# A change to a kernel

A Trainium2 kernel in raw Bass. Each change is traced through the code before it is run; then its result is given, and at the end why.

## The inputs

The reference program's inputs, by name, type and shape:

~~~text
x: float32 [3125, 128]
src: int32 [100000]
dst: int32 [100000]
edge_attr_16: float32 [100000, 16]
edge_attr_6: float32 [100000, 6]
L0_gnn_W: float32 [128, 128]
L0_gnn_a: float32 [4, 80]
L1_gnn_W_neigh: float32 [128, 128]
L1_gnn_b_neigh: float32 [128]
L1_gnn_W_self: float32 [128, 128]
L1_gnn_b_self: float32 [128]
L2_gnn_Wg: float32 [128, 128]
L2_gnn_Ws: float32 [128, 128]
L2_gnn_bg: float32 [128]
L2_gnn_W1: float32 [128, 512]
L2_gnn_b1: float32 [512]
L2_gnn_W2: float32 [512, 512]
L2_gnn_b2: float32 [512]
L2_gnn_W3: float32 [512, 128]
L2_gnn_b3: float32 [128]
L3_gnn_W: float32 [128, 128]
L3_gnn_b: float32 [128]
L3_gnn_We: float32 [6, 128]
L3_gnn_be: float32 [128]
~~~

## The kernel

This version passes the check below. Parts that the changes do not touch are left out, as marked.

~~~python
import concourse.bass as bass
from concourse import mybir
from contextlib import ExitStack
FP32 = mybir.dt.float32
BF16 = mybir.dt.bfloat16
FP16 = mybir.dt.float16
I32 = mybir.dt.int32
ALU = mybir.AluOpType
ACT = mybir.ActivationFunctionType
AX = mybir.AxisListType.X
ds = bass.ds
N = 3125
E = 100000
F = 128
# ... lines 15 to 18 left out
TS = 96
NT = -(-N // TS)
LAST = N - TS * (NT - 1)
NPAD = NT * TS
EP, EC = 125, 800
# ... lines 24 to 36 stand in the diff
E6C = 3 * EF3
OCOL = TS + E6C
HCOL = 64
FAR = 20000.0
# ... lines 41 to 47 left out
class Steps:
    def __init__(self, eng, sem):
        self.eng, self.sem, self.n, self.at = eng, sem, 0, 0
    def done(self, ins):
        ins.then_inc(self.sem, 1)
        self.n += 1
    def wait(self):
        self.eng.wait_ge(self.sem, self.at + self.n)
    def __call__(self, ins):
        self.done(ins)
        self.wait()
def gnn_stack(nc, x, src, dst, ea16, ea6, W0, a0, Wn, bn, Wsf, bs, Wg, Ws, bg, W1, b1, W2, b2, W3, b3, W4, b4, We, be, out):
    ctx = ExitStack()
    with ctx:
        def sb(name, shape, dt=FP32):
            return ctx.enter_context(nc.sbuf_tensor(name, shape, dt))
        def sem(name):
            return ctx.enter_context(nc.semaphore(name))
# ... lines 66 to 68 left out
        records = dram("records", [CH * NC, W])
        counts = dram("counts", [NT, TS, DW], FP16)
        arenaA = sb("arenaA", [128, NC * W])
        arenaB = sb("arenaB", [128, EC * W])
        arenaC = sb("arenaC", [128, 6 * EC + 500])
        ident = sb("ident", [128, 128])
        identb = sb("identb", [128, 128], BF16)
        ones = sb("ones", [128, 128])
# ... lines 77 to 85 stand in the diff
        xT, esum = arenaD[:, 0:NPAD], arenaD[:, NPAD:2 * NPAD]
        w0s = sb("w0s", [F, F])
        w0T = sb("w0T", [F, F])
        ablk = sb("ablk", [F, 2 * HEADS])
        edgeblk = sb("edgeblk", [128, 8 * HEADS])
# ... lines 91 to 93 left out
        wgs = sb("wgs", [F, 2, F])
        w4s = sb("w4s", [F, F])
        wext = sb("wext", [128, F])
        brow1 = sb("brow1", [2, F])
        brow3 = sb("brow3", [1, F])
# ... lines 99 to 107 stand in the diff
        smalls = sb("smalls", [128, 2, 48])
        ea16s = arenaA[0:EP, 0:EC * EF0]
        rec = arenaB[0:EP, :].rearrange("p (c w) -> p c w", w=W)
# ... lines 111 to 118 stand in the diff
        HE = EC // 2 * EF3
        ysflat = ys[:, :, :].rearrange("p t f -> p (t f)")
        e6h = [ysflat[0:EP, 0:HE], esum[0:EP, 0:HE]]
        TP = 3
        TT = NT // TP
        tpiece = ysflat[0:TS, HE:HE + TT * TW].rearrange("p (t w) -> p t w", w=TW)
        SP_ = 24
# ... lines 126 to 138 stand in the diff
        zerow = arenaC[:, 6 * EC - BANK:6 * EC]
        lut = arenaD[0:TS, 2 * NPAD - NC * 6:2 * NPAD].bitcast(BF16).rearrange("p (c h) -> p c h", h=12)
        o = 0
        stat = arenaC[:, o:o + UN * GR * 64].bitcast(BF16).rearrange("p (s f) -> p s f", f=128); o += UN * GR * 64
        statf = arenaC[:, o:o + UN * GR * TS].rearrange("p (s f) -> p s f", f=TS); o += UN * GR * TS
# ... lines 144 to 158 left out
        BW = BT * TS
# ... lines 160 to 163 left out
        acc = [ctx.enter_context(nc.psum_tensor(f"acc{b}", [128, BANK], FP32)) for b in range(8)]
        psT = acc[7][0:TS, 0:256].bitcast(BF16).rearrange("p (j e) -> p j e", j=GR)
        psS = acc[7][:, 256:256 + GR * HEADS * 3]
        ld_ends, ld_x, ld_e16, ld_e6, ld_w, ld_w2, ld_w3 = (
            sem(n) for n in ("ld_ends", "ld_x", "ld_e16", "ld_e6", "ld_w", "ld_w2", "ld_w3"))
        pool_step, pool_passed, consts, sent_done, e6_split = (sem(n) for n in ("pool_step", "pool_passed", "consts", "sent_done", "e6_split"))
        prep_in, prep_out = sem("prep_in"), sem("prep_out")
        piece_ready, piece_done = sem("piece_ready"), sem("piece_done")
        ein_ready, eT_in, eT_out, el_in, el_out = (sem(n) for n in ("ein_ready", "eT_in", "eT_out", "el_in", "el_out"))
        dve_step, act_step, act_passed = sem("dve_step"), sem("act_step"), sem("act_passed")
        totals_ready, prefix_in, rank_done = (sem(n) for n in ("totals_ready", "prefix_in", "rank_done"))
        maps_ready, recs_in = sem("maps_ready"), sem("recs_in")
        scattered = [sem(f"scattered{h}") for h in range(2)]
# ... lines 177 to 185 stand in the diff
        xh_ready, halves_ready, xT_in, xT_ready = (sem(n) for n in ("xh_ready", "halves_ready", "xT_in", "xT_ready"))
        tile_used, neigh_out, deg_in, deg_out = (sem(n) for n in ("tile_used", "neigh_out", "deg_in", "deg_out"))
        blk_ready, blk_used, out_done = sem("blk_ready"), sem("blk_used"), sem("out_done")
        mlp_in, mlp_out = sem("mlp_in"), sem("mlp_out")
        TURNS = NG // UN
        block = ctx.enter_context(nc.Block())
        @block.sync
        def _(sp):
            for lo, hi in ((0, 112), (112, EP)):
                sp.dma_start(srci[lo:hi, :], src.rearrange("(p c) -> p c", p=EP)[lo:hi, :]).then_inc(ld_ends, 16)
                sp.dma_start(dsti[lo:hi, :], dst.rearrange("(p c) -> p c", p=EP)[lo:hi, :]).then_inc(ld_ends, 16)
            sp.wait_ge(consts, 1)
            sp.dma_start(xs[0:TS, 0:NT - 1, :], x[0:TS * (NT - 1), :].rearrange("(t p) f -> p t f", p=TS)).then_inc(ld_x, 16)
            sp.dma_start(xs[0:LAST, NT - 1, :], x[TS * (NT - 1):N, :]).then_inc(ld_x, 16)
            sp.dma_start(w0s[:, :], W0).then_inc(ld_w, 16)
# ... lines 201 to 204 left out
            for j in range(8):
                sp.dma_start(edgeblk[EF0 * j:EF0 * j + EF0, HEADS * j:HEADS * j + HEADS],
                             a0[:, 2 * HF:2 * HF + EF0].rearrange("h d -> d h"), allow_slow_non_contiguous=True).then_inc(ld_w, 16)
            for lo, hi in ((0, 112), (112, EP)):
                sp.dma_start(ea16s[lo:hi, :], ea16.rearrange("(p c) d -> p (c d)", p=EP)[lo:hi, :]).then_inc(ld_e16, 16)
                for k in range(2):
                    sp.dma_start(e6h[k][lo:hi, :],
                                 ea6.rearrange("(p c) d -> p (c d)", p=EP)[lo:hi, k * HE:(k + 1) * HE]).then_inc(ld_e6, 16)
            for k in range(SP_):
                sp.dma_start(records.rearrange("(p c) w -> p c w", c=NC)[:, k * (NC // SP_):(k + 1) * (NC // SP_), :],
                             sent).then_inc(sent_done, 16)
            for to, frm in ((wnT[:, :], Wn), (wsT[:, :], Wsf),
                            (wgs[:, 0, :], Wg), (wgs[:, 1, :], Ws), (w4s[:, :], W4),
                            (brow1[0:1, :], bn.rearrange("(a f) -> a f", a=1)),
                            (brow1[1:2, :], bs.rearrange("(a f) -> a f", a=1)),
                            (brow3[0:1, :], b3.rearrange("(a f) -> a f", a=1)),
                            (bcol[:, 0:1], bg.rearrange("(p a) -> p a", a=1)),
# ... lines 222 to 227 left out
                sp.dma_start(to, frm, allow_slow_non_contiguous=True).then_inc(ld_w2, 16)
            for k in range(TP):
                sp.wait_ge(piece_ready, k + 1)
                sp.dma_start(table[k * TT * TS:(k + 1) * TT * TS, :].rearrange("(t p) f -> p t f", p=TS),
                             tpiece).then_inc(piece_done, 16)
# ... lines 233 to 245 stand in the diff
                sp.dma_start(to, frm).then_inc(ld_w3, 16)
            for lay in range(3):
                if lay:
                    sp.wait_ge(tile_used, NT * lay)
                sp.dma_start(ring0, counts[0, :, :]).then_inc(count_in[AR], 16)
                for s in range(AR):
                    sp.dma_start(ring[:, s, :], counts[1 + s, :, :]).then_inc(count_in[s], 16)
                with sp.Fori(1, (NT - 1) // AR) as i:
                    for s in range(AR):
                        sp.wait_ge(tile_used, i * AR + (NT * lay + 2 + s - AR))
                        sp.dma_start(ring[:, s, :],
                                     counts[ds(i * AR + (1 + s), 1), :, :].rearrange("t p d -> p (t d)")).then_inc(count_in[s], 16)
            sp.wait_ge(x_ready, 4)
            sp.dma_start(out[0:TS * (NT - 1), :].rearrange("(t p) f -> p t f", p=TS), xs[0:TS, 0:NT - 1, :]).then_inc(out_done, 16)
            sp.dma_start(out[TS * (NT - 1):N, :], xs[0:LAST, NT - 1, :]).then_inc(out_done, 16)
            sp.wait_ge(out_done, 32)
        @block.gpsimd
        def _(pool):
# ... lines 264 to 270 left out
            nc.gpsimd.memset(zerob[:, :], 0.0).then_inc(consts, 1)
            step.done(nc.gpsimd.memset(ones[:, :], 1.0))
            step.done(nc.gpsimd.memset(ident[:, :], 0.0))
            step.done(nc.gpsimd.memset(degsel[:, :], 0.0))
            step(nc.gpsimd.memset(tril[:, :], 1.0))
            step.done(nc.gpsimd.affine_select(out=tril[:, :], in_=tril[:, :], compare_op=ALU.is_gt, fill=0.0,
# ... lines 277 to 288 stand in the diff
            pool.sem_inc(consts, 1)
            pool.wait_ge(ld_e6, 64)
            for k in range(2):
                e = e6h[k].rearrange("p (c d) -> p c d", d=EF3)
                to = recb[:, k * (EC // 2):(k + 1) * (EC // 2), :]
                for part in range(3):
                    at = 2 * R_E6 + EF3 * part
                    step(nc.gpsimd.tensor_copy(to[:, :, at:at + EF3], e))
# ... lines 297 to 306 stand in the diff
                    c0 = i * (2 * HALF) + h * HALF
                    if not isinstance(i, int):
                        pool.wait_ge(scattered[h], i * (16 * HALF))
                    step.done(nc.gpsimd.tensor_copy(places[:, h, :], posi[:, ds(c0, HALF)]))
                    step(nc.gpsimd.tensor_copy(batch[:, h, :, :], rec[:, ds(c0, HALF), :]))
                    pool.sem_inc(pool_passed, 1)
                    for s in range(HALF):
# ... lines 314 to 325 stand in the diff
                c0 = i * SLOTS + k * GR
                step(nc.gpsimd.tensor_copy(
                    rowid[:, k * GR:(k + 1) * GR],
                    recs[:, ds(c0, GR), R_DST:R_DST + 1].rearrange("p c w -> p (c w)").bitcast(I32)))
                pool.sem_inc(pool_passed, 1)
# ... lines 331 to 336 left out
            with pool.Fori(1, TURNS) as i:
                step.at = i * UN - UN
                for k in range(UN):
                    pool.wait_ge(msg_ready, i * UN + (k + 1 - UN))
                    gather(i, k)
        @block.tensor
        def _(pe):
            pe.wait_ge(consts, 2)
            pe.wait_ge(ld_w, 16 * (1 + 2 * HEADS + 8))
            nc.tensor.transpose(acc[0][:, 0:F], w0s[:, :], ident[:, :]).then_inc(prep_in, 1)
# ... lines 347 to 349 left out
            nc.tensor.transpose(acc[2][:, 0:F], wnT[:, :], ident[:, :]).then_inc(prep_in, 1)
            nc.tensor.transpose(acc[3][:, 0:F], wsT[:, :], ident[:, :]).then_inc(prep_in, 1)
            pe.wait_ge(prep_out, 4)
            pe.wait_ge(ld_x, 32)
            def turn_x(q, first):
                if q == 8:
                    pe.wait_ge(xT_ready, first + 1)
# ... lines 357 to 362 left out
            for t in range(NT):
                if t >= 4:
                    pe.wait_ge(prep_out, 4 + t - 3)
# ... lines 366 to 373 stand in the diff
                    last = nc.tensor.transpose(acc[5][:, k * EP:(k + 1) * EP], ein[:, k * 128:(k + 1) * 128], ident[0:EP, 0:EP])
                last.then_inc(eT_in, 1)
                pe.wait_ge(eT_out, i + 1)
                for k in range(4):
                    last = nc.tensor.matmul(acc[6][0:EP, k * 32:(k + 1) * 32], eT[:, k * EP:(k + 1) * EP], edgeblk[:, :],
# ... lines 379 to 382 left out
            pe.wait_ge(lut_in, 1)
# ... lines 384 to 386 left out
            last.then_inc(lut_pe, 1)
            pe.wait_ge(lut_act, 1)
            for k in range(24):
                if k >= 4:
                    pe.wait_ge(lut_act, k - 2)
                nc.tensor.matmul(acc[k % 4][0:TS, 0:NC // 2], s3T[:, k // 2, :], inTile[:, (k % 2) * (NC // 2):(k % 2 + 1) * (NC // 2)],
                                 start=True, stop=True).then_inc(lut_pe, 1)
            pe.wait_ge(lut_act, 25)
            pe.wait_ge(el_out, EC // 32)
            pe.wait_ge(prep_out, 4 + NT)
            pe.wait_ge(offs_read, 1)
            pe.wait_ge(zero_ready, 1)
            for b in range(7):
                last = nc.tensor.matmul(acc[b][:, :], zerob[:, :], zerow[:, :].bitcast(BF16)[:, 0:BANK], start=True, stop=False, skip_group_check=True)
            def turn_stat(i, k):
                pe.wait_ge(stat_ready, i * UN + k + 1)
                if not (isinstance(i, int) and i * UN + k == 0):
                    pe.wait_ge(looked, i * UN + k)
                for j in range(GR):
                    last = nc.tensor.transpose(psT[:, j, :], stat[:, (k % UN) * GR + j, 0:TS], identb[:, :])
                last.then_inc(turned, 1)
            def look_up(i, k):
                pe.wait_ge(dT_ready, i * UN + k + 1)
                for j in range(GR):
                    c = (i * UN + k) * GR + j
# ... lines 412 to 439 stand in the diff
            turn(0)
            with pe.Fori(1, TURNS - 1) as i:
                turn(i)
            turn(TURNS - 1, last=True)
            for lay in range(3):
# ... lines 445 to 458 left out
                def count_tile(k, tile, start):
                    for h, half in enumerate((xh, xl)):
                        for b, (at, n) in enumerate(DB):
                            last = nc.tensor.matmul(acc[b][:, 0:n], half[:, ds(k, 1), :].rearrange("p t f -> p (t f)"),
                                                    tile[:, at:at + n], start=start and h == 0, stop=False,
                                                    skip_group_check=True)
# ... lines 465 to 472 left out
                for q in range(NB):
                    tiles = range(q * BT, min(NT, q * BT + BT))
                    n = len(tiles) * TS
                    cols = slice(q * BW, q * BW + n)
                    if lay == 1:
                        at = 9 * q
# ... lines 479 to 515 left out
        def _(act):
# ... lines 517 to 530 left out
            for t in range(NT):
# ... lines 532 to 537 left out
                nc.scalar.copy(ssrc[:, t, :], acc[t % 4][0:TS, TW:TW + HEADS]).then_inc(prep_out, 1)
            act.wait_ge(ld_e16, 32)
            def edge_logits(i):
                nc.scalar.copy(ein[:, :], ea16s[:, ds(i * 512, 512)]).then_inc(ein_ready, 1)
                act.wait_ge(eT_in, i + 1)
                nc.scalar.copy(eT[:, :], acc[5][:, 0:4 * EP]).then_inc(eT_out, 1)
                act.wait_ge(el_in, i + 1)
                nc.scalar.copy(rec[:, ds(i * 32, 32), R_EA:R_EA + HEADS],
                               acc[6][0:EP, 0:128].rearrange("p (c h) -> p c h", h=HEADS)).then_inc(el_out, 1)
# ... lines 547 to 551 left out
            def copy_stat(i, k):
                act.wait_ge(turned, i * UN + k + 1)
                s = (k % UN) * GR
                nc.scalar.copy(dT[:, s:s + GR, :], psT[:, :, :]).then_inc(dT_ready, 1)
# ... lines 556 to 584 stand in the diff
                        copy_stat(i, k + 2)
# ... lines 586 to 606 stand in the diff
            turn(0)
            with act.Fori(1, TURNS - 1) as i:
                turn(i)
            turn(TURNS - 1, last=True)
            act.wait_ge(main_done, NC)
# ... lines 612 to 616 left out
            for lay in range(4):
# ... lines 618 to 625 left out
                if lay != 1:
                    act.wait_ge(tile_used, NT * (lay + 1))
                    for b, (at, n) in enumerate(DB):
                        nc.scalar.mul(neT[:, at:at + n], acc[b][:, 0:n], 1.0 / XS).then_inc(neigh_out, 1)
                else:
                    for q in range(NB):
                        n = min(NPAD - q * BW, BW)
                        at = 9 * q
                        act.wait_ge(mlp_in, at + 1)
                        nc.scalar.activation(h0[:, 0:n], acc[7][:, 0:n], ACT.Relu, bias=bcol[:, 0:1]).then_inc(mlp_out, 1)
                        for m in range(KH):
                            act.wait_ge(mlp_in, at + 2 + m)
                            nc.scalar.activation(h1[:, m, 0:n], acc[m][:, 0:n], ACT.Tanh, bias=bcol[:, 1 + m:2 + m]).then_inc(mlp_out, 1)
                        for m in range(KH):
                            act.wait_ge(mlp_in, at + 6 + m)
                            nc.scalar.activation(h2[:, m, 0:n], acc[4 + m][:, 0:n], ACT.Tanh, bias=bcol[:, 1 + KH + m:2 + KH + m]).then_inc(mlp_out, 1)
        @block.vector
        def _(dve):
            step = Steps(dve, dve_step)
# ... lines 645 to 687 stand in the diff
                if part < 2:
                    step(V.tensor_tensor(ssrc[:, :, :], ssrc[:, :, :], s3[:, :, :, part], ALU.subtract))
            step(V.memset(mf[0:1, 0, :], 0.0))
# ... lines 691 to 713 stand in the diff
            dve.wait_ge(maps_ready, 1)
            dve.wait_ge(consts, 3)
            dve.wait_ge(recs_in, 16)
            V.memset(zerow[:, :], 0.0).then_inc(zero_ready, 1)
            def stat_group(i, k):
# ... lines 719 to 728 stand in the diff
                z = smalls[:, k % 2, 0:16]
                z3 = z.rearrange("p (j h) -> p j h", h=HEADS)
                dve.wait_ge(src_logits, i * UN + k + 1)
                V.tensor_reduce(z, psS[:, :].rearrange("p (a b) -> p a b", b=3), AX, ALU.add).then_inc(looked, 1)
# ... lines 733 to 741 left out
                V.tensor_tensor(z3, z3, m.rearrange("p (j a) -> p j a", a=1).to_broadcast([128, GR, HEADS]), ALU.subtract).then_inc(shifted, 1)
# ... lines 743 to 781 left out
            before = step.n
            with dve.Fori(1, TURNS - 1) as i:
                step.at = i * PER_TURN - PER_TURN
                turn(i)
                assert step.n == before + PER_TURN
# ... lines 787 to 793 stand in the diff
            V.tensor_scalar(scr, yr, 0.0, None, ALU.min).then_inc(elu_in, 1)
            dve.wait_ge(elu_in, 1)
            step(V.scalar_tensor_tensor(yr, yr, 0.0, xr, ALU.max, ALU.add))
            dve.wait_ge(elu_exp, 1)
            step(V.scalar_tensor_tensor(yr, scr, -1.0, yr, ALU.add, ALU.add))
            def wide(v):
                return v.rearrange("p (t a) -> p t a", a=1).to_broadcast([TS, NT, F])
            def norm():
# ... lines 802 to 806 left out
                V.tensor_scalar(st[0:TS, 0, :], st[0:TS, 0, :], 1.0 / F, EPS, ALU.mult, ALU.add).then_inc(root_in, 1)
            for lay in range(4):
# ... lines 809 to 811 left out
                V.tensor_tensor(xr, xr, wide(st[0:TS, 2, :]), ALU.mult).then_inc(x_ready, 1)
# ... lines 813 to 858 left out
~~~

## The check

Each version is built for the chip and then run in the instruction-level simulator with its race detector on. The run must end, and the outputs must be finite and agree with the reference within bounds. A version can fail by a data race, a semaphore race, a deadlock, NaN or inf, wrong values, a read of memory that it has not written, or a refusal by the build. The simulator fills memory that was never written with NaN and refuses most reads of bytes that still belong to an earlier tile. The race detector takes semaphore waits and drains, with what follows from them, as order. Queue order serves between TensorE's matmuls and transposes, except in the row-tile case below; on another engine it does not order a compute instruction's write after an earlier compute instruction's read, whatever the distance. It also counts as data races, when nothing orders them, two engines on one PSUM bank and 32-partition quadrant, reads included; two matmuls from different row tiles of one tiling mode into one bank and quadrant; and two Pool instructions in which different Q7 cores both read or both write the same 16 partitions, the cores being counted from each operand's start partition. A wait on an engine's compute instruction covers its earlier compute instructions. Most reads of SBUF or PSUM bytes last written under another tensor's name are refused, padding included.

## Change 1, to the kernel above

~~~diff
--- before.py
+++ after.py
@@ -24,13 +24,17 @@
 CH = 128
 GR = 4
 UN = 4
-NC = -(-(E // CH + NT) // (GR * UN)) * GR * UN
+NBIN = 2 * NT
+NC = -(-(E // CH + NBIN) // (GR * UN)) * GR * UN
 NG = NC // GR
 SLOTS = GR * UN
 BANK = 512
 DW = 3136
 DB = [(b * BANK, min(BANK, DW - b * BANK)) for b in range(-(-DW // BANK))]
-CEN = 1562
+HB = 3
+LOW = HB * BANK
+HW_ = DW - LOW
+BLOCKS = [64, 96, 160, 240, 240]
 W = 16
 R_DST, R_DC, R_SL, R_EA, R_E6 = 0, 1, 2, 3, 7
 TW = F + HEADS
@@ -77,9 +81,9 @@
         zerob = sb("zerob", [128, 128], BF16)
         tril = sb("tril", [128, 128])
         degsel = sb("degsel", [128, F])
-        iotad = sb("iotad", [128, DW], FP16)
+        iotad = sb("iotad", [128, HW_], FP16)
         iotas = sb("iotas", [128, TS], BF16)
-        binid = sb("binid", [128, NT])
+        binid = sb("binid", [128, NBIN])
         xs = sb("xs", [128, NT, F])
         ys = sb("ys", [128, NT, F])
         arenaD = sb("arenaD", [128, 2 * NPAD])
@@ -99,9 +103,10 @@
         bcol = sb("bcol", [F, 1 + 2 * KH])
         ssrc = sb("ssrc", [TS, NT, HEADS])
         s3 = sb("s3", [TS, NT, HEADS, 3], BF16)
-        bins = sb("bins", [128, 8, NT])
-        binsi = sb("binsi", [128, NT], I32)
-        tmap = sb("tmap", [1, 3, NC + 1], I32)
+        bins = sb("bins", [128, 6, NBIN])
+        carry = sb("carry", [EP, NBIN])
+        binsi = sb("binsi", [128, NBIN], I32)
+        tmap = sb("tmap", [1, 2, NC + 1], I32)
         st = sb("st", [128, 3, NT])
         places = sb("places", [EP, 2, SLOTS], I32)
         rowid = sb("rowid", [128, SLOTS], I32)
@@ -111,8 +116,14 @@
         recb = arenaB[0:EP, :].bitcast(BF16).rearrange("p (c w) -> p c w", w=2 * W)
         parts = [arenaC[0:EP, k * EC:(k + 1) * EC] for k in range(6)]
         srci, dsti = parts[0].bitcast(I32), parts[1].bitcast(I32)
-        mask, cum, srcf, tidf, pos, zero = parts
-        posi, parti = parts[5].bitcast(I32), parts[1].bitcast(I32)
+        srcf, half, tidf, work, pos = parts[0], parts[1], parts[2], parts[3], parts[4]
+        posi = parts[5].bitcast(I32)
+        MB = max(BLOCKS)
+        binb = parts[0][:, 0:EC // 2].bitcast(BF16)
+        masks = [parts[0][:, EC // 2 + k * MB // 2:EC // 2 + (k + 1) * MB // 2] for k in range(2)]
+        cums = [parts[1][:, k * MB:(k + 1) * MB] for k in range(2)]
+        zero = parts[2][:, 0:MB]
+        whole = [parts[2][:, (k + 1) * MB:(k + 2) * MB].bitcast(I32) for k in range(2)]
         eT = arenaC[:, 6 * EC:6 * EC + 4 * EP]
         ein = xT[0:EP, 0:512]
         batch = xT[0:EP, 512:512 + 2 * SLOTS * W].rearrange("p (h s w) -> p h s w", h=2, s=SLOTS)
@@ -126,13 +137,15 @@
         sent = esum[:, HE:HE + NC // SP_ * W].rearrange("p (c w) -> p c w", w=W)
         mf = arenaC[0:NT, 0:3 * (NC + 1)].rearrange("p (k c) -> p k c", k=3)
         s3T = arenaC[0:NT, 3 * (NC + 1):3 * (NC + 1) + 6 * TS].bitcast(BF16).rearrange("p (k s) -> p k s", k=12)
+        assert 3 * (NC + 1) + 6 * TS <= 5 * EC
         inTile = arenaC[0:NT, 6 * EC:6 * EC + NC // 2].bitcast(BF16)
         endc = bins[0:NT, 0, 0:2]
+        beside = bins[0:NT, 1, 0:NT]
         recs = arenaA[:, :].rearrange("p (c w) -> p c w", w=W)
         recsb = arenaA[:, :].bitcast(BF16).rearrange("p (c w) -> p c w", w=2 * W)
-        hot = [arenaB[:, s * DW // 2:(s + 1) * DW // 2].bitcast(FP16) for s in range(GR)]
-        o = GR * DW // 2
-        stage = arenaB[0:TS, o:o + DW].bitcast(FP16); o += DW
+        hot = [arenaB[:, s * HW_ // 2:(s + 1) * HW_ // 2].bitcast(FP16) for s in range(GR)]
+        o = GR * HW_ // 2
+        stage = arenaB[0:TS, o:o + DW // 2].bitcast(FP16); o += DW // 2
         msg = arenaB[:, o:o + 2 * GR * F].rearrange("p (s f) -> p s f", f=F); o += 2 * GR * F
         gt = arenaB[:, o:o + SLOTS * TW].rearrange("p (s w) -> p s w", w=TW); o += SLOTS * TW
         assert o <= EC * W
@@ -177,9 +190,11 @@
         gathered = [sem(f"gathered{s}") for s in range(SLOTS)]
         stat_ready, statf_ready, turned, dT_ready = (sem(n) for n in ("stat_ready", "statf_ready", "turned", "dT_ready"))
         src_logits, looked, shifted, exped, msg_ready = (sem(n) for n in ("src_logits", "looked", "shifted", "exped", "msg_ready"))
-        hot_ready, main_done, evac_done, stage_free, stored = (
-            sem(n) for n in ("hot_ready", "main_done", "evac_done", "stage_free", "stored"))
-        lut_in, lut_pe, lut_act, banks_free = (sem(n) for n in ("lut_in", "lut_pe", "lut_act", "banks_free"))
+        hot_ready, main_done, copied, six_out, six_zero, released = (
+            sem(n) for n in ("hot_ready", "main_done", "copied", "six_out", "six_zero", "released"))
+        half_out, half_stored, half_free = ([sem(f"{n}{h}") for h in ("low", "high")] for n in ("out_", "stored_", "free_"))
+        pair_masks, pair_counts, ranked = sem("pair_masks"), sem("pair_counts"), sem("ranked")
+        lut_in, lut_pe, lut_act = (sem(n) for n in ("lut_in", "lut_pe", "lut_act"))
         offs_read, zero_ready, chunk_ids, esum_ready = (sem(n) for n in ("offs_read", "zero_ready", "chunk_ids", "esum_ready"))
         count_in = [sem(f"count_in{s}") for s in range(AR + 1)]
         elu_in, elu_exp, root_in, root_out, x_ready = (sem(n) for n in ("elu_in", "elu_exp", "root_in", "root_out", "x_ready"))
@@ -233,13 +248,14 @@
             for h in range(2):
                 sp.wait_ge(scattered[h], 8 * EC)
             sp.dma_start(arenaA[:, :], records.rearrange("(p c) w -> p (c w)", c=NC)).then_inc(recs_in, 16)
-            sp.sem_inc(stage_free, 2)
+            for h in range(2):
+                sp.sem_inc(half_free[h], 1)
             with sp.Fori(0, NT) as t:
-                sp.wait_ge(evac_done, t + 1)
-                sp.dma_start(counts[ds(t, 1), :, :].rearrange("t p d -> p (t d)"),
-                             stage[:, ds((t % 2) * DW, DW)]).then_inc(stored, 16)
-                sp.wait_ge(stored, t * 16 + 16)
-                sp.sem_inc(stage_free, 1)
+                for h, (lo, hi) in enumerate(((0, LOW), (LOW, DW))):
+                    sp.wait_ge(half_out[h], t + 1)
+                    sp.dma_start(counts[ds(t, 1), :, lo:hi].rearrange("t p d -> p (t d)"), stage[:, lo:hi]).then_inc(half_stored[h], 16)
+                    sp.wait_ge(half_stored[h], t * 16 + 16)
+                    sp.sem_inc(half_free[h], 1)
             sp.wait_ge(main_done, NC)
             sp.wait_ge(msg_ready, NG)
             for to, frm in ((w1s, W1), (w2s, W2.rearrange("(k p) n -> p k n", p=F)), (w3s, W3.rearrange("(k p) n -> p k n", p=F))):
@@ -277,12 +293,12 @@
                                               base=0, pattern=[[1, 128]], channel_multiplier=-1))
             step.done(nc.gpsimd.affine_select(out=degsel[:, :], in_=degsel[:, :], compare_op=ALU.not_equal, fill=1.0,
                                               base=-OCOL, pattern=[[0, F]], channel_multiplier=1))
-            step.done(nc.gpsimd.iota(binid[:, :], pattern=[[1, NT]], base=0, channel_multiplier=0,
+            step.done(nc.gpsimd.iota(binid[:, :], pattern=[[1, NBIN]], base=0, channel_multiplier=0,
                                      allow_small_or_imprecise_dtypes=True))
             step(nc.gpsimd.affine_select(out=ident[:, :], in_=ident[:, :], compare_op=ALU.not_equal, fill=1.0,
                                          base=0, pattern=[[-1, 128]], channel_multiplier=1))
             nc.gpsimd.tensor_copy(identb[:, :], ident[:, :]).then_inc(consts, 1)
-            step.done(nc.gpsimd.iota(iotad[:, :], pattern=[[1, DW]], base=-CEN, channel_multiplier=0,
+            step.done(nc.gpsimd.iota(iotad[:, :], pattern=[[1, HW_]], base=0, channel_multiplier=0,
                                      allow_small_or_imprecise_dtypes=True))
             step(nc.gpsimd.iota(iotas[:, :], pattern=[[1, TS]], base=0, channel_multiplier=0,
                                      allow_small_or_imprecise_dtypes=True))
@@ -297,10 +313,6 @@
                     if part < 2:
                         step(nc.gpsimd.tensor_tensor(e, e, to[:, :, at:at + EF3], ALU.subtract))
             pool.wait_ge(sent_done, 16 * SP_)
-            pool.wait_ge(rank_done, 1)
-            nc.gpsimd.iota(mf[:, 1, :], pattern=[[1, NC + 1]], base=0, channel_multiplier=0,
-                           allow_small_or_imprecise_dtypes=True).then_inc(chunk_ids, 1)
-            pool.wait_ge(el_out, EC // 32)
             HALF = SLOTS
             def scatter(i):
                 for h in range(2):
@@ -314,12 +326,24 @@
                         nc.gpsimd.indirect_dma_start(
                             out=records, out_offset=bass.IndirectOffsetOnAxis(ap=places[:, h, s:s + 1], axis=0),
                             in_=batch[:, h, s, :], in_offset=None).then_inc(scattered[h], 16)
-            scatter(0)
-            with pool.Fori(1, EC // (2 * HALF)) as i:
-                step.at = i * 4 - 4
-                scatter(i)
-            step.n += 2 * (EC // HALF) - 8
+            start = 0
+            before = step.n
+            for blk, cols in enumerate(BLOCKS):
+                pool.wait_ge(ranked, blk + 1)
+                pool.wait_ge(el_out, (start + cols) // 32)
+                first, end = start // (2 * HALF), (start + cols) // (2 * HALF)
+                if blk == 0:
+                    scatter(0)
+                    first = 1
+                step.n = before + 4
+                with pool.Fori(first, end) as i:
+                    step.at = i * 4 - 4
+                    scatter(i)
+                start += cols
             step.at = 0
+            step.n = before + 2 * (EC // HALF)
+            nc.gpsimd.iota(mf[:, 1, :], pattern=[[1, NC + 1]], base=0, channel_multiplier=0,
+                           allow_small_or_imprecise_dtypes=True).then_inc(chunk_ids, 1)
             pool.wait_ge(recs_in, 16)
             pool.wait_ge(piece_done, 16 * TP)
             def gather(i, k):
@@ -366,8 +390,8 @@
                 nc.tensor.matmul(acc[t % 4][0:TS, 0:F + 2 * HEADS], xT[:, t * TS:(t + 1) * TS], wcat[:, :],
                                  start=True, stop=True).then_inc(prep_in, 1)
             pe.wait_ge(totals_ready, 1)
-            nc.tensor.matmul(acc[4][0:EP, 0:NT], tril[0:EP, 0:EP], bins[0:EP, 0, :], start=True, stop=True)
-            nc.tensor.matmul(acc[4][:, 64:64 + NT], ones[0:EP, :], bins[0:EP, 0, :], start=True, stop=True).then_inc(prefix_in, 1)
+            nc.tensor.matmul(acc[4][0:EP, 0:NBIN], tril[0:EP, 0:EP], bins[0:EP, 0, :], start=True, stop=True)
+            nc.tensor.matmul(acc[4][:, 128:128 + NBIN], ones[0:EP, :], bins[0:EP, 0, :], start=True, stop=True).then_inc(prefix_in, 1)
             def edge_logits(i):
                 pe.wait_ge(ein_ready, i + 1)
                 for k in range(4):
@@ -412,28 +436,42 @@
                     last = nc.tensor.matmul(psS[:, j * 12:(j + 1) * 12], dT[:, (k % UN) * GR + j, :],
                                             lut[:, ds(c, 1), :].rearrange("p c h -> p (c h)"), start=True, stop=True)
                 last.then_inc(src_logits, 1)
-            def main(i, k, chunks):
-                pe.wait_ge(msg_ready, i * UN + k + 1)
-                pe.wait_ge(statf_ready, i * UN + k + 1)
-                for j in chunks:
-                    c = (i * UN + k) * GR + j
-                    s = (k % UN) * GR + j
-                    pe.wait_ge(banks_free, c + 1)
-                    pe.wait_ge(hot_ready, c + 1)
-                    for b, (at, n) in enumerate(DB):
-                        nc.tensor.matmul(acc[b][:, 0:n], stat[:, s, :], hot[j][:, at:at + n], start=False, stop=False,
-                                         skip_group_check=True)
-                    nc.tensor.matmul(acc[6][0:TS, HCOL:HCOL + F], statf[:, s, :], msg[:, (k % 2) * GR + j, :],
-                                     start=False, stop=False, skip_group_check=True).then_inc(main_done, 1)
+            def products(i, k, j, high):
+                s = (k % UN) * GR + j
+                pe.wait_ge(hot_ready, (i * UN + k) * GR + (j + 1))
+                for b, (at, n) in enumerate(DB[HB:] if high else DB[:HB]):
+                    nc.tensor.matmul(acc[b + HB * high][:, 0:n], stat[:, s, :], hot[j][:, b * BANK:b * BANK + n],
+                                     start=False, stop=False, skip_group_check=True)
+                nc.tensor.matmul(acc[6][0:TS, HCOL:HCOL + F], statf[:, s, :], msg[:, (k % 2) * GR + j, :],
+                                 start=False, stop=False, skip_group_check=True).then_inc(main_done, 1)
+            def group(i, k, ahead, chunk):
+                for j in range(GR):
+                    chunk(j)
+                    if ahead and j == 0:
+                        turn_stat(i, k + 2)
+                    if ahead and j == 1:
+                        look_up(i, k + 2)
             def turn(i, last=False):
                 for k in range(UN):
-                    main(i, k, (0,))
-                    if not (last and k + 2 >= UN):
-                        turn_stat(i, k + 2)
-                    main(i, k, (1,))
-                    if not (last and k + 2 >= UN):
-                        look_up(i, k + 2)
-                    main(i, k, (2, 3))
+                    ahead = not (last and k + 2 >= UN)
+                    pe.wait_ge(msg_ready, i * UN + k + 1)
+                    pe.wait_ge(statf_ready, i * UN + k + 1)
+                    code = pe.value_load(tmap[0:1, 1, ds(i * UN + k, 1)], min_val=0, max_val=NBIN + 1)
+                    with pe.If(code == 0):
+                        def chunk(j):
+                            own = pe.value_load(tmap[0:1, 0, ds((i * UN + k) * GR + j, 1)], min_val=1, max_val=NBIN + 1)
+                            pe.wait_ge(released, own)
+                            with pe.If(own % 2 == 1):
+                                products(i, k, j, 0)
+                            with pe.Else():
+                                products(i, k, j, 1)
+                        group(i, k, ahead, chunk)
+                    with pe.Else():
+                        pe.wait_ge(released, code)
+                        with pe.If(code % 2 == 1):
+                            group(i, k, ahead, lambda j: products(i, k, j, 0))
+                        with pe.Else():
+                            group(i, k, ahead, lambda j: products(i, k, j, 1))
             for k in range(2):
                 turn_stat(0, k)
                 look_up(0, k)
@@ -556,29 +594,43 @@
                 if not (isinstance(i, int) and i * UN + k < UN):
                     act.wait_ge(main_done, (i * UN + k) * GR - (UN - 1) * GR)
                 nc.scalar.copy(statf[:, s:s + GR, :], stat[:, s:s + GR, 0:TS]).then_inc(statf_ready, 1)
+            def evacuate(tile, code, high):
+                banks = list(enumerate(DB))[HB:2 * HB] if high else list(enumerate(DB))[:HB]
+                for b, (at, n) in banks:
+                    last = nc.scalar.copy(stage[:, at:at + n], acc[b][0:TS, 0:n])
+                last.then_inc(copied, 1)
+                act.wait_ge(copied, code)
+                for b, (at, n) in banks:
+                    last = nc.scalar.copy(acc[b][0:TS, 0:n], zerow[0:TS, 0:n])
+                last.then_inc(half_out[high], 1)
             def check_chunk(i, k, j):
                 c = (i * UN + k) * GR + j
-                ends = act.value_load(tmap[0:1, 1, ds(c, 1)], min_val=0, max_val=1)
-                with act.If(ends != 0):
-                    tile = act.value_load(tmap[0:1, 0, ds(c, 1)], min_val=0, max_val=NT - 1)
+                now = act.value_load(tmap[0:1, 0, ds(c, 1)], min_val=1, max_val=NBIN + 1)
+                then = act.value_load(tmap[0:1, 0, ds(c + 1, 1)], min_val=1, max_val=NBIN + 1)
+                with act.If(now != then):
+                    code = act.value_load(tmap[0:1, 0, ds(c, 1)], min_val=1, max_val=NBIN)
+                    tile = (code - 1) // 2
                     act.wait_ge(main_done, c + 1)
-                    act.wait_ge(stage_free, tile + 1)
-                    for b, (at, n) in enumerate(DB):
-                        nc.scalar.copy(stage[:, ds((tile % 2) * DW + at, n)], acc[b][0:TS, 0:n])
-                    nc.scalar.copy(ys[0:TS, ds(tile, 1), :].rearrange("p t f -> p (t f)"), acc[6][0:TS, HCOL:HCOL + F]).then_inc(act_step, 1)
-                    act.wait_ge(act_step, tile + 1)
-                    for b in range(7):
-                        n = BANK if b < 6 else HCOL + F
-                        last = nc.scalar.copy(acc[b][0:TS, 0:n], zerow[0:TS, 0:n])
-                    last.then_inc(evac_done, 1)
-                    act.wait_ge(evac_done, tile + 1)
-                    act.sem_inc(act_passed, 1)
-                act.sem_inc(banks_free, 1)
+                    with act.If(now % 2 == 1):
+                        act.wait_ge(half_free[0], tile + 1)
+                        evacuate(tile, code, 0)
+                    with act.Else():
+                        act.wait_ge(half_free[1], tile + 1)
+                        nc.scalar.copy(stage[:, 2 * LOW:DW], acc[6][0:TS, 0:DW - 2 * LOW])
+                        nc.scalar.copy(ys[0:TS, ds(tile, 1), :].rearrange("p t f -> p (t f)"), acc[6][0:TS, HCOL:HCOL + F]).then_inc(six_out, 1)
+                        act.wait_ge(six_out, tile + 1)
+                        nc.scalar.copy(acc[6][0:TS, 0:HCOL + F], zerow[0:TS, 0:HCOL + F]).then_inc(six_zero, 1)
+                        act.wait_ge(six_zero, tile + 1)
+                        act.wait_ge(half_out[0], tile + 1)
+                        act.sem_inc(released, 1)
+                        evacuate(tile, code, 1)
+                        act.wait_ge(half_out[1], tile + 1)
+                        act.sem_inc(released, 1)
             def turn(i, last=False):
                 for k in range(UN):
                     if not (last and k + 1 >= UN):
                         exp_group(i, k + 1)
-                    ending = act.value_load(tmap[0:1, 2, ds(i * UN + k, 1)], min_val=0, max_val=GR)
+                    ending = act.value_load(tmap[0:1, 1, ds(i * UN + k + NG, 1)], min_val=0, max_val=GR)
                     with act.If(ending != 0):
                         check_chunk(i, k, 0)
                     if not (last and k + 2 >= UN):
@@ -586,21 +638,6 @@
                     with act.If(ending != 0):
                         for j in range(1, GR):
                             check_chunk(i, k, j)
-                    with act.If(ending == 0):
-                        act.sem_inc(banks_free, GR)
-            act.wait_ge(lut_pe, 1)
-            for k in range(2):
-                last = nc.scalar.copy(s3T[:, k * 6:k * 6 + 6, :], acc[k][0:NT, :].bitcast(BF16)[:, 0:6 * TS].rearrange("p (k s) -> p k s", k=6))
-            last.then_inc(lut_act, 1)
-            for k in range(24):
-                act.wait_ge(lut_pe, k + 2)
-                last = nc.scalar.copy(lut[:, (k % 2) * (NC // 2):(k % 2 + 1) * (NC // 2), k // 2], acc[k % 4][0:TS, 0:NC // 2])
-                last.then_inc(lut_act, 1)
-            act.wait_ge(lut_act, 25)
-            act.sem_inc(lut_in, 1)
-            act.wait_ge(maps_ready, 1)
-            act.wait_ge(zero_ready, 1)
-            act.sem_inc(banks_free, 1)
             copy_stat(0, 0)
             exp_group(0, 0)
             copy_stat(0, 1)
@@ -645,43 +682,66 @@
             V = nc.vector
             dve.wait_ge(ld_ends, 64)
             step.done(V.tensor_copy(rec[:, :, R_DST].bitcast(I32), dsti))
-            step.done(V.tensor_scalar(rec[:, :, R_DC], dsti, float(-CEN), None, ALU.add))
-            step.done(V.tensor_copy(srcf, srci))
-            step(V.tensor_scalar(pos.bitcast(I32), srci, 5, None, ALU.logical_shift_right))
-            step(V.tensor_scalar(tidf, pos.bitcast(I32), 1.0 / 3, -1.0 / 3, ALU.mult, ALU.add))
+            step.done(V.tensor_copy(work, srci))
+            step.done(V.tensor_scalar(pos, dsti, float(LOW), -float(LOW), ALU.is_ge, ALU.mult))
+            step(V.tensor_scalar(posi, srci, 5, None, ALU.logical_shift_right))
+            step.done(V.tensor_tensor(rec[:, :, R_DC], pos, dsti, ALU.add))
+            step(V.tensor_scalar(tidf, posi, 1.0 / 3, -1.0 / 3, ALU.mult, ALU.add))
             step(V.tensor_scalar(tidf, tidf, RNE, None, ALU.add))
             step(V.tensor_scalar(tidf, tidf, -RNE, None, ALU.add))
-            step(V.scalar_tensor_tensor(rec[:, :, R_SL], tidf, float(-TS), srcf, ALU.mult, ALU.add))
+            step(V.scalar_tensor_tensor(rec[:, :, R_SL], tidf, float(-TS), work, ALU.mult, ALU.add))
+            step.done(V.tensor_scalar(half, pos, -1023.0 / LOW, 1.0, ALU.mult, ALU.add))
+            step(V.tensor_scalar(work, pos, -0.5 / LOW, None, ALU.mult))
+            step.done(V.tensor_tensor(work, work, tidf, ALU.add))
+            dve.wait_ge(consts, 2)
+            step.wait()
+            for t in range(NT):
+                step(V.scalar_tensor_tensor(pos, tidf, binid[0:EP, t:t + 1], half, ALU.is_equal, ALU.mult,
+                                            accum_out=bins[0:EP, 1, t:t + 1]))
+            step(V.tensor_copy(binsi[0:EP, 0:NT], bins[0:EP, 1, 0:NT]))
+            step.done(V.tensor_scalar(binsi[0:EP, NT:NBIN], binsi[0:EP, 0:NT], 10, None, ALU.logical_shift_right))
+            step.done(V.tensor_scalar(binb, work, 2.0, None, ALU.mult))
+            step(V.tensor_scalar(binsi[0:EP, 0:NT], binsi[0:EP, 0:NT], 1023, None, ALU.bitwise_and))
             step.done(V.memset(zero, 0.0))
-            step(V.memset(pos, 0.0))
-            dve.wait_ge(consts, 2)
-            for b in range(NT):
-                step(V.tensor_scalar(mask, tidf, binid[0:EP, b:b + 1], 0.0, ALU.is_equal, ALU.add, accum_out=bins[0:EP, 0, b:b + 1]))
-            V.tensor_copy(bins[0:EP, 1, :], bins[0:EP, 0, :]).then_inc(totals_ready, 1)
+            V.tensor_copy(bins[0:EP, 0, :].rearrange("p (t h) -> p h t", h=2),
+                          binsi[0:EP, :].rearrange("p (h t) -> p h t", h=2)).then_inc(totals_ready, 1)
+            dve.wait_ge(totals_ready, 1)
+            step.wait()
             dve.wait_ge(prefix_in, 1)
-            step(V.tensor_scalar(bins[:, 2, :], acc[4][:, 64:64 + NT], float(CH - 1), None, ALU.add))
+            step(V.tensor_scalar(bins[:, 2, :], acc[4][:, 128:128 + NBIN], float(CH - 1), None, ALU.add))
             step(V.tensor_copy(binsi[:, :], bins[:, 2, :]))
             step(V.tensor_scalar(binsi[:, :], binsi[:, :], 7, None, ALU.logical_shift_right))
+            step.done(V.memset(bins[:, 5, :], 0.0))
             step(V.tensor_copy(bins[:, 3, :], binsi[:, :]))
             step(V.tensor_scalar(bins[:, 3, :], bins[:, 3, :], 1.0, None, ALU.max))
-            step(V.memset(bins[:, 5, :], 0.0))
             step(V.tensor_tensor_scan(bins[:, 4, :], bins[:, 3, :], bins[:, 5, :], 0.0, ALU.add, ALU.add))
-            step(V.tensor_tensor(bins[:, 6, :], bins[:, 4, :], bins[:, 3, :], ALU.subtract))
-            step(V.tensor_scalar(bins[:, 6, :], bins[:, 6, :], float(CH), -1.0, ALU.mult, ALU.add))
-            V.tensor_tensor(bins[0:EP, 7, :], bins[0:EP, 6, :], acc[4][0:EP, 0:NT], ALU.add).then_inc(offs_read, 1)
+            step(V.tensor_tensor(bins[:, 2, :], bins[:, 4, :], bins[:, 3, :], ALU.subtract))
+            step(V.tensor_scalar(bins[:, 2, :], bins[:, 2, :], float(CH), -1.0, ALU.mult, ALU.add))
+            V.tensor_tensor(carry[:, :], bins[0:EP, 2, :], acc[4][0:EP, 0:NBIN], ALU.add).then_inc(offs_read, 1)
             dve.wait_ge(offs_read, 1)
-            for b in range(NT):
-                step(V.tensor_scalar(mask, tidf, binid[0:EP, b:b + 1], None, ALU.is_equal))
-                step(V.tensor_tensor_scan(cum, mask, zero, bins[0:EP, 7, b:b + 1], ALU.add, ALU.add))
-                step(V.tensor_tensor(cum, cum, mask, ALU.mult))
-                step(V.tensor_tensor(pos, pos, cum, ALU.add))
-            step(V.tensor_copy(posi, pos))
-            step.done(V.tensor_scalar(parti, posi, CH - 1, None, ALU.bitwise_and))
-            step(V.tensor_scalar(mask.bitcast(I32), posi, 7, None, ALU.logical_shift_right))
-            step(V.tensor_copy(srcf, mask.bitcast(I32)))
-            step(V.tensor_copy(tidf, parti))
-            step(V.scalar_tensor_tensor(pos, tidf, float(NC), srcf, ALU.mult, ALU.add))
-            V.tensor_copy(posi, pos).then_inc(rank_done, 1)
+            start = 0
+            for cols in BLOCKS:
+                at = slice(start, start + cols)
+                for b in range(0, NBIN, 2):
+                    for u in range(2):
+                        step.done(V.tensor_scalar(masks[u].bitcast(BF16)[:, 0:cols], binb[:, at], binid[0:EP, b + u:b + u + 1], None, ALU.is_equal))
+                    step.wait()
+                    for u in range(2):
+                        step.done(V.tensor_tensor_scan(cums[u][:, 0:cols], masks[u].bitcast(BF16)[:, 0:cols], zero[:, 0:cols],
+                                                       carry[:, b + u:b + u + 1], ALU.add, ALU.add))
+                    step.wait()
+                    for u in range(2):
+                        step.done(V.tensor_copy(carry[:, b + u:b + u + 1], cums[u][:, cols - 1:cols]))
+                        step(V.copy_predicated(pos[:, at], masks[u].bitcast(mybir.dt.int16)[:, 0:cols], cums[u][:, 0:cols]))
+                step(V.tensor_copy(posi[:, at], pos[:, at]))
+                step.done(V.tensor_scalar(whole[0][:, 0:cols], posi[:, at], CH - 1, None, ALU.bitwise_and))
+                step(V.tensor_scalar(whole[1][:, 0:cols], posi[:, at], 7, None, ALU.logical_shift_right))
+                step.done(V.tensor_copy(cums[0][:, 0:cols], whole[0][:, 0:cols]))
+                step(V.tensor_copy(cums[1][:, 0:cols], whole[1][:, 0:cols]))
+                step(V.scalar_tensor_tensor(pos[:, at], cums[0][:, 0:cols], float(NC), cums[1][:, 0:cols], ALU.mult, ALU.add))
+                V.tensor_copy(posi[:, at], pos[:, at]).then_inc(ranked, 1)
+                start += cols
+            dve.wait_ge(ranked, len(BLOCKS))
             dve.wait_ge(prep_out, 4 + NT)
             for part in range(3):
                 step(V.tensor_copy(s3[:, :, :, part], ssrc[:, :, :]))
@@ -691,23 +751,24 @@
             dve.wait_ge(chunk_ids, 1)
             for k in range(2):
                 if k:
-                    step(V.tensor_copy(bins[:, 5, :], bins[:, 4, :]))
-                    step(V.memset(bins[:, 5, NT - 1:NT], FAR))
+                    step(V.tensor_copy(beside, bins[0:NT, 4, 1:NBIN:2]))
+                    step(V.memset(beside[:, NT - 1:NT], FAR))
                 else:
-                    step(V.tensor_tensor(bins[:, 5, :], bins[:, 4, :], bins[:, 3, :], ALU.subtract))
-                step(V.tensor_tensor(bins[0:NT, 6, :], bins[0:NT, 5, :], ident[0:NT, 0:NT], ALU.mult))
-                step(V.tensor_reduce(endc[:, k:k + 1], bins[0:NT, 6, :], AX, ALU.add))
+                    step(V.tensor_tensor(beside, bins[0:NT, 4, 0:NBIN:2], bins[0:NT, 3, 0:NBIN:2], ALU.subtract))
+                step(V.tensor_tensor(bins[0:NT, 2, 0:NT], beside, ident[0:NT, 0:NT], ALU.mult))
+                step(V.tensor_reduce(endc[:, k:k + 1], bins[0:NT, 2, 0:NT], AX, ALU.add))
             step(V.tensor_scalar(mf[:, 2, 0:NC], mf[:, 1, 0:NC], endc[:, 0:1], None, ALU.is_ge))
             dve.wait_ge(el_out, EC // 32)
             V.scalar_tensor_tensor(inTile, mf[:, 1, 0:NC], endc[:, 1:2], mf[:, 2, 0:NC], ALU.is_lt, ALU.mult).then_inc(lut_in, 1)
-            for b in range(NT):
+            for b in range(NBIN):
                 step(V.scalar_tensor_tensor(mf[0:1, 0, :], mf[0:1, 1, :], bins[0:1, 4, b:b + 1], mf[0:1, 0, :], ALU.is_ge, ALU.add))
-            m = mf[0:1, 0, :]
-            step.done(V.tensor_scalar(tmap[:, 0, 0:NC], m[:, 0:NC], float(NT - 1), None, ALU.min))
-            step.done(V.tensor_tensor(tmap[:, 1, 0:NC], m[:, 1:NC + 1], m[:, 0:NC], ALU.subtract))
-            m4 = m[:, 0:NC].rearrange("p (g j) -> p g j", j=GR)
-            e4 = m[:, 1:NC + 1].rearrange("p (g j) -> p g j", j=GR)
-            step(V.tensor_tensor(tmap[:, 2, 0:NG].rearrange("p (g j) -> p g j", j=1), e4[:, :, GR - 1:GR], m4[:, :, 0:1], ALU.subtract))
+            step.done(V.tensor_scalar(tmap[:, 0, :], mf[0:1, 0, :], 1.0, None, ALU.add))
+            m4 = mf[0:1, 0, 0:NC].rearrange("p (g j) -> p g j", j=GR)
+            e4 = mf[0:1, 0, 1:NC + 1].rearrange("p (g j) -> p g j", j=GR)
+            one = mf[0:1, 2, 0:NG].rearrange("p (g j) -> p g j", j=1)
+            step.done(V.tensor_tensor(tmap[:, 1, NG:2 * NG].rearrange("p (g j) -> p g j", j=1), e4[:, :, GR - 1:GR], m4[:, :, 0:1], ALU.subtract))
+            step(V.tensor_tensor(one, m4[:, :, GR - 1:GR], m4[:, :, 0:1], ALU.is_equal))
+            step(V.scalar_tensor_tensor(tmap[:, 1, 0:NG].rearrange("p (g j) -> p g j", j=1), m4[:, :, 0:1], 1.0, one, ALU.add, ALU.mult))
             dve.wait_ge(lut_in, 2)
             step(V.memset(stat[:, :, :], 0.0))
             V.memset(stat[:, :, OCOL:OCOL + 2], 1.0).then_inc(maps_ready, 1)
@@ -719,10 +780,9 @@
                 s = (k % UN) * GR
                 if not (isinstance(i, int) and i * UN + k < UN):
                     dve.wait_ge(main_done, (i * UN + k) * GR - (UN - 1) * GR)
-                for j in range(GR):
-                    c = (i * UN + k) * GR + j
-                    V.tensor_scalar(stat[:, s + j, 0:TS], iotas[:, :], recs[:, ds(c, 1), R_SL:R_SL + 1].rearrange("p c w -> p (c w)"),
-                                    None, ALU.is_equal)
+                V.tensor_tensor(stat[:, s:s + GR, 0:TS],
+                                iotas[:, :].rearrange("p (a f) -> p a f", a=1).to_broadcast([128, GR, TS]),
+                                recs[:, ds((i * UN + k) * GR, GR), R_SL:R_SL + 1].to_broadcast([128, GR, TS]), ALU.is_equal)
                 V.tensor_copy(stat[:, s:s + GR, TS:OCOL],
                               recsb[:, ds((i * UN + k) * GR, GR), 2 * R_E6:2 * R_E6 + E6C]).then_inc(stat_ready, 1)
             def logits(i, k):
@@ -787,7 +847,8 @@
             step.at = 0
             step.n = before + PER_TURN * (TURNS - 2)
             turn(TURNS - 1, last=True)
-            dve.wait_ge(evac_done, NT)
+            for h in range(2):
+                dve.wait_ge(half_out[h], NT)
             dve.wait_ge(esum_ready, 1)
             step.done(V.memset(neT[:, DW:NPAD], 0.0))
             V.memset(esum[:, DW:NPAD], 0.0).then_inc(esum_ready, 1)
~~~

### Trace

1. Inventory, in the diff's order.
 - Constants: `NBIN = 2 * NT`, with a new `NC`. `CEN` goes; `HB`, `LOW`, `HW_` and `BLOCKS` come.
 - The views of `arenaC` and `arenaB` (`binb`, `masks`, `cums`, `zero`, `whole`, `hot`, `stage`) are recut.
 - Semaphores: `evac_done`, `stage_free`, `stored` and `banks_free` go. `copied`, `six_out`, `six_zero`, `released`, `half_out`, `half_stored`, `half_free`, `pair_masks`, `pair_counts` and `ranked` come. `lut_in`, `lut_pe` and `lut_act` stay.
 - SP: each tile is stored in two halves.
 - Pool: scatter runs per block, and the iota into `mf` moves behind it.
 - TensorE: the prefix matmuls widen, and the main loop branches on `tmap` codes.
 - ScalarE: `evacuate` and `check_chunk` are rewritten, and fifteen lines before `copy_stat(0, 0)` are removed.
 - VectorE: binning, ranking, the maps and `stat_group` are rewritten, as is the final wait.

2. Sizes. NT = ceil(3125/96) = 33, NPAD = 3168, NBIN = 66. NC was ceil(814/16)*16 = 816 and is now ceil(847/16)*16 = 848, so NG = 212 and TURNS = 53. `tmap[:, 1, NG:2*NG]` ends at 424 of 849 and fits. `inTile` holds 424 fp32 words after 6*800, inside the 500 spare. `mf` plus `s3T` ends at 2547 + 576 = 3123, below `pos` at 3200. `stat` and `statf` keep their forms.

3. Does everything that divides NC still divide it? `sent` is `NC // SP_` chunks wide and `SP_ = 24` is untouched. Before, 816/24 = 34 exactly. Now 848//24 = 35, and the last fill, k = 23, covers chunks 805 to 839. Chunks 840 to 847 of each partition row of `records` get no sentinel. Scatter does not have to reach them: the expected use is about 781 + 33 chunks, although NC provides for 847. `sp.dma_start(arenaA[:, :], records...)` then copies all 848. This is a real fault: those bytes are unwritten, and this copy reads them.

4. VectorE binning. `pos` is -1536 for a high destination, so `half` = 1 + 1023 = 1024; -1023/1536 is exactly -341/512. The sum is low + 1024*high. The shift by 10 and the mask 1023 split it, with counts of at most 800. `half` takes `dsti`'s bytes only after the `step` calls that follow the `R_DC` read. `binb` takes `srci`'s bytes after `work` was copied and `posi` computed, both waited for. `zero` replaces `tidf` after the last accumulating op. These aliases close by the `step` waits.

5. PSUM prefix. `acc[4]` columns 0 to 65 and 128 to 193 lie in one bank, and each matmul starts and stops on its own. The second `start` clears written-bits, not data, as the Trainium skill's PSUM page states. No later matmul adds to the first output, so its data survives. The read waits for `prefix_in`.

6. Scatter blocks. Block ends are 64, 160, 320, 560 and 800. The loop ranges are 1–2, 2–5, 5–10, 10–17 and 17–25, with `scatter(0)` in front. Iteration 17 covers columns 544 to 575 and runs only after `ranked` reaches 5. The `el_out` waits are 2, 5, 10, 17 and 25. In each loop `step.n` restarts at before + 4 and `step.at` is 4i - 4: i = 1 gives before + 4, i = 24 gives before + 96, and the end is before + 100 = before + 2*50. The counts agree. All 25 iterations put 16*32*25 increments over the two semaphores, 6400 each, which equals `8 * EC`.

7. The moved iota. Pool writes `mf[:, 1, :]`, words 849 to 1697, which overlap `cums` and `zero`. `pool.wait_ge(ranked, 5)` covers VectorE's last use of them, and VectorE waits for `chunk_ids` before reading. This place is ordered.

8. Removed ScalarE lines and the waits that go with them. The block held `act.wait_ge(lut_pe, 1)`, the two copies into `s3T` with `last.then_inc(lut_act, 1)`, the 24 copies into `lut` with their `lut_act` increments, `act.sem_inc(lut_in, 1)`, the waits for `maps_ready` and `zero_ready`, and `banks_free`. Is it put back elsewhere? The hunk header reads `-586,21 +638,6`: three context lines on each side and fifteen removed. The rewritten `evacuate`, `check_chunk` and `turn` contain no `lut_act` or `lut_in`. No other hunk adds either increment.

9. Who still waits? TensorE keeps `pe.wait_ge(lut_in, 1)`, which VectorE's `inTile` write meets. It issues the `s3` transposes, increments `lut_pe`, and stops at `pe.wait_ge(lut_act, 1)` with the value at 0. VectorE's `dve.wait_ge(lut_in, 2)` sees 1 and never 2, so `maps_ready` is never raised and no `stat_group` follows. ScalarE goes to `copy_stat(0, 0)` and waits for `turned >= 1`. That comes from `turn_stat(0, 0)` on TensorE, which stands behind the `lut_act` wait and also needs `stat_ready` from VectorE. TensorE, VectorE and ScalarE all stand still. Omitted unchanged lines cannot hold the block, since its old position, lines 591 to 605, is exactly what is deleted.

10. Remaining places, briefly. SP raises each `half_free` to 1, and then to t + 2 after tile t's store; tile 0 low waits for 1, tile 1 low for 2, which matches. `released` counts code - 1 after each ended bin, while TensorE asks for `released >= own`, so bin code 1 needs 1. The deleted `banks_free` block gave that initial 1, and no printed new line gives `released` a first increment. ScalarE would wait for `turned` and TensorE for `released`: a second deadlock behind the first.

11. Weighing. The missing `lut_act` and `lut_in` increments stop three engines on every schedule, and the missing first `released` is a second stall of the same kind. The short sentinel fill comes earlier in time, at the load of `records`. If the simulator objects to copying unwritten DRAM bytes, the report would be an unwritten read or NaN instead. Whether a plain DMA is refused there is less certain than the stall. The forecast is a deadlock, with the unwritten read as its rival.

Verdict before the run: it deadlocks (chance of passing: 2 in 100).

### Result

The version failed with a data race.

~~~text
RaceCondition: Single-core race (core 0)
WRITE(places) without proper synchronization with prior op READ(places) that updates scattered0 to 16, but this WRITE only waited on scattered0 >= 0.
Prior Instruction I-391 :  PL DMACopy out=[dt.float32@records_set:[[16, 108544], [1, 16]]] in=[dt.float32@arenaD_set+512:[[6336, 125], [1, 16]], dt.int32@places_set:[[32, 125], [1, 1]], R[Pool_last_index_389]] queue=qPoolDynamic mode=Copy oob_is_err=True cce_op=AluOpType.bypass single_packet=False ant_dge_precooked=False  update:S[scattered0]+=16
Current Instruction I-494 :  PL TensorCopy out=[dt.int32@places_set:[[32, 125], [1, 16]]] in=[dt.int32@arenaC_set+4032:[[5300, 125], [1, 16]]]  update:S[pool_step]++1
~~~

## Why change 1 failed

Another version passed the same check. Against the failing version (the hunks that bear on the fault; 6 others are left out):

~~~diff
--- before.py
+++ after.py
@@ -133,8 +133,9 @@
         TP = 3
         TT = NT // TP
         tpiece = ysflat[0:TS, HE:HE + TT * TW].rearrange("p (t w) -> p t w", w=TW)
-        SP_ = 24
-        sent = esum[:, HE:HE + NC // SP_ * W].rearrange("p (c w) -> p c w", w=W)
+        SC = (NPAD - HE) // W
+        PADS = -(-NC // SC)
+        sent = esum[:, HE:HE + SC * W].rearrange("p (c w) -> p c w", w=W)
         mf = arenaC[0:NT, 0:3 * (NC + 1)].rearrange("p (k c) -> p k c", k=3)
         s3T = arenaC[0:NT, 3 * (NC + 1):3 * (NC + 1) + 6 * TS].bitcast(BF16).rearrange("p (k s) -> p k s", k=12)
         assert 3 * (NC + 1) + 6 * TS <= 5 * EC
@@ -225,9 +226,10 @@
                 for k in range(2):
                     sp.dma_start(e6h[k][lo:hi, :],
                                  ea6.rearrange("(p c) d -> p (c d)", p=EP)[lo:hi, k * HE:(k + 1) * HE]).then_inc(ld_e6, 16)
-            for k in range(SP_):
-                sp.dma_start(records.rearrange("(p c) w -> p c w", c=NC)[:, k * (NC // SP_):(k + 1) * (NC // SP_), :],
-                             sent).then_inc(sent_done, 16)
+            for k in range(PADS):
+                n = min(SC, NC - k * SC)
+                sp.dma_start(records.rearrange("(p c) w -> p c w", c=NC)[:, k * SC:k * SC + n, :],
+                             sent[:, 0:n, :]).then_inc(sent_done, 16)
             for to, frm in ((wnT[:, :], Wn), (wsT[:, :], Wsf),
                             (wgs[:, 0, :], Wg), (wgs[:, 1, :], Ws), (w4s[:, :], W4),
                             (brow1[0:1, :], bn.rearrange("(a f) -> a f", a=1)),
@@ -312,12 +314,12 @@
                     step(nc.gpsimd.tensor_copy(to[:, :, at:at + EF3], e))
                     if part < 2:
                         step(nc.gpsimd.tensor_tensor(e, e, to[:, :, at:at + EF3], ALU.subtract))
-            pool.wait_ge(sent_done, 16 * SP_)
+            pool.wait_ge(sent_done, 16 * PADS)
             HALF = SLOTS
             def scatter(i):
                 for h in range(2):
                     c0 = i * (2 * HALF) + h * HALF
-                    if not isinstance(i, int):
+                    if not (isinstance(i, int) and i == 0):
                         pool.wait_ge(scattered[h], i * (16 * HALF))
                     step.done(nc.gpsimd.tensor_copy(places[:, h, :], posi[:, ds(c0, HALF)]))
                     step(nc.gpsimd.tensor_copy(batch[:, h, :, :], rec[:, ds(c0, HALF), :]))
@@ -638,6 +641,17 @@
                     with act.If(ending != 0):
                         for j in range(1, GR):
                             check_chunk(i, k, j)
+            act.wait_ge(lut_pe, 1)
+            for k in range(2):
+                last = nc.scalar.copy(s3T[:, k * 6:k * 6 + 6, :], acc[k][0:NT, :].bitcast(BF16)[:, 0:6 * TS].rearrange("p (k s) -> p k s", k=6))
+            last.then_inc(lut_act, 1)
+            for k in range(24):
+                act.wait_ge(lut_pe, k + 2)
+                last = nc.scalar.copy(lut[:, (k % 2) * (NC // 2):(k % 2 + 1) * (NC // 2), k // 2], acc[k % 4][0:TS, 0:NC // 2])
+                last.then_inc(lut_act, 1)
+            act.wait_ge(lut_act, 25)
+            act.sem_inc(lut_in, 1)
+            act.sem_inc(released, 2)
             copy_stat(0, 0)
             exp_group(0, 0)
             copy_stat(0, 1)
~~~

The guard in `scatter` caused it: `if not isinstance(i, int): pool.wait_ge(scattered[h], i * (16 * HALF))`. `scatter(0)` is a plain Python call and has nothing to wait for. The first entry of `BLOCKS` is 64, so the loop after it is `pool.Fori(1, 2)`, a single trip. The message gives a fixed source for I-494, `arenaC_set+4032`: `posi` starts at 5*800 = 4000, so `c0` = 32, which is i = 1, h = 0. The one-trip loop therefore likely handed the body the integer 1, and the wait for 16*16 = 256 was not emitted. `tensor_copy(places[:, 0, :], ...)` then overwrites the offsets that I-391, an indirect DMA of trip 0 (source `arenaD_set+512`, start of `batch`), reads. The checker found only `scattered0 >= 0` in force.

The repaired guard, `if not (isinstance(i, int) and i == 0)`, emits the wait for an integer 1 too, and that cures the fault. In the original kernel the loop was `pool.Fori(1, EC // (2 * HALF))`, 24 trips, so the guard held.

By the Trainium skill's DMA page, the full completion semaphore orders later work after a DMA. The missing wait also left `batch`, the payload, free to be overwritten, so a chip could write wrong records; not run.

The trace in hindsight. Step 6 went wrong. It listed the ranges "1–2, 2–5, ..." and checked `step.n`, `ranked`, `el_out` and the final 6400, but never ran the body of the one-trip range. It assumed that `pool.wait_ge(scattered[h], ...)` stood in every loop trip. The printed guard `if not isinstance(i, int)` ties that wait to the type of `i`, and `Fori(1, 2)` is the only range in this loop with one trip.

Step 10 misread `released`: it rises by two when a high half ends, not after each bin. The start value needed is 2, since code 2 waits for 2, and the passing version adds `act.sem_inc(released, 2)`.

The deadlock of steps 8 and 9 rests on deleted lines and looks real, but the race stopped the run first; not run. The passing version restores the `lut_act` and `lut_in` increments. Step 9 gave the block's old position as lines 591 to 605; by the hunk header the removed lines are 589 to 603, and the `lut` block is 591 to 603. Step 3's short fill, 24*35 = 840 of 848 chunks, was also real; `PADS` and `min(SC, NC - k * SC)` now cover all of `NC`.

To carry over. When a loop is split into blocks, run the shortest block by hand and check that every wait guarded by the type of the loop index is still emitted there, above all where a one-trip range may give a plain integer.
